# A change to a kernel

A Trainium2 kernel in raw Bass. Each change is traced through the code before it is run; then its result is given, and at the end why.

## The inputs

From the reference program:

~~~python
kernel_name = 'mk_decoder_preln_d1_seqx_r2_f0b5b6'
~~~

The reference program's inputs, by name, type and shape:

~~~text
x: float32 [2, 2048, 512]
ctx_1024: float32 [2, 77, 512]
L0_attn_W_q: float32 [512, 512]
L0_attn_W_k: float32 [512, 512]
L0_attn_W_v: float32 [512, 512]
L0_attn_W_o: float32 [512, 512]
L0_ffn_weights: float32 [512, 512]
L0_ffn_scale: float32 [512]
L0_ffn_bias: float32 [512]
~~~

## The kernel

This version passes the check below. Parts that the changes do not touch are left out, as marked.

~~~python
from contextlib import ExitStack
import numpy as np
import concourse.bass as bass
from concourse import mybir
F32 = mybir.dt.float32
F16 = mybir.dt.float16
ALU = mybir.AluOpType
ACT = mybir.ActivationFunctionType
AX_X = mybir.AxisListType.X
P = 128
B, S, D = 2, 2048, 512
H = 16
DK = D // H
T = 77
NTOK = B * S
CH = D // P
BLK = 512
TB = BLK // P
NBLK = NTOK // BLK
WS = 64.0
EPS = 1e-5
CLIP = 100.0
SM_SCALE = 1.0 / float(np.sqrt(np.float32(DK)))
KT = S // P
UQ = 1024
NU = B * H * S // UQ
NSTEP = NU * KT
SR = 3 * DK
MR = SR
AHEAD = 24
NP = 8
POOL_TILES = (0, 1, 3, 4, 6, 7, 9, 10, 12, 13)
UH = S // UQ
QT = UQ // P
KB = S // 512
HS = UH * KT
ITER = 2 * HS
UNITS = ITER // KT
TBLK = 256
def after(eng, sem, count):
    if isinstance(count, int) and count <= 0:
        return
    eng.wait_ge(sem, count)
def apart(eng, passed, *waits):
    for sem, c in waits:
        after(eng, sem, c)
    eng.sem_inc(passed)
def decoder_layer(nc, x, ctx_in, wq, wk, wv, wo, wf, fscale, fbias, ident_in, cos_in, sin_in, out):
    r_scr = nc.dram_tensor("r_scr", (2, UQ), F32, kind="Internal").ap()
    q_scr = nc.dram_tensor("q_scr", (B, 2, D, S), F16, kind="Internal").ap()
    k_scr = nc.dram_tensor("k_scr", (B, 2, D, S), F16, kind="Internal").ap()
    att_scr = nc.dram_tensor("att_scr", (B, D, S), F32, kind="Internal").ap()
# ... lines 53 to 55 left out
    with ExitStack() as top:
        def sb(name, shape, dt, st=top):
            return st.enter_context(nc.sbuf_tensor(name, shape, dt))
        def sem(name, st=top):
            return st.enter_context(nc.semaphore(name))
        ps = top.enter_context(nc.psum_tensor("ps", [P, 8, 512], F32))
        ident = sb("ident", [P, P], F32)
        v_all = sb("v_all", [P, B * H, KT, DK], F32)
        mxs = Maxima(sb, sem, ps, ident, q_scr, k_scr, top)
        project(nc, sb, sem, ps, ident, v_all, mxs, x_t, (wq, wk, wv), ident_in, cos_in, sin_in, q_scr, k_scr)
        wT = {"wo": sb("woT", [P, 2, CH, D], F16)}
        wfT = sb("wfT", [P, CH, D], F16)
        ctxT = sb("ctxT", [P, B, 2, CH, T], F16)
        ctxr = sb("ctxr", [T, B, 2, D], F16)
        fsc = sb("fsc", [P, D], F32)
        fbi = sb("fbi", [P, D], F32)
        late = late_weights(sb, sem, ps, wT, wfT, ctxT, ctxr, ident, fsc, fbi, ctx_in, wo, wf, fscale, fbias, top)
        attend(nc, sb, sem, ps, v_all, mxs, r_scr, att_scr, late)
        tail(nc, sb, sem, ps, wT, wfT, ctxT, ctxr, ident, fsc, fbi, x_s, att_scr, out_s)
class Weights:
    BANKS = (2, 3, 4, 5, 6, 7)
    def __init__(self, sb, sem, ps, ident, raw, dram, st):
        self.T = [sb(f"w{m}T", [P, 2, CH, D], F16, st) for m in "qkv"]
        self.ps, self.ident, self.raw, self.dram = ps, ident, raw, dram
        self.w_in = [sem(f"w_in{i}", st) for i in range(3)]
        self.turned = sem("w_turned", st)
        self.hi_done = sem("w_hi", st)
        self.lo_done = sem("w_lo", st)
    def in_order(self, m, a, pattern):
        return a.rearrange(pattern, e=2) if m < 2 else a
    def dst(self, m, c, half):
        return self.in_order(m, self.T[m][:, half, c, :], "p (e r) -> p e r")
    def src(self, m, c):
        return self.in_order(m, self.ps[:, self.bank(m, c), :], "p (r e) -> p e r")
    def bank(self, m, c):
        return self.BANKS[(CH * m + c) % len(self.BANKS)]
    def load(self, sp, m):
        sp.dma_start(self.raw[m], self.dram[m].rearrange("(o p) i -> p o i", p=P)).then_inc(self.w_in[m], 16)
    def turn(self, pe, m):
        pe.wait_ge(self.w_in[m], 16)
        for c in range(CH):
            j = CH * m + c
            after(pe, self.hi_done, j - len(self.BANKS) + 1)
            after(pe, self.lo_done, j - len(self.BANKS) + 1)
            for o in range(CH):
                ins = pe.transpose(self.ps[:, self.bank(m, c), o * P:(o + 1) * P], self.raw[m][:, o, c * P:(c + 1) * P],
                                   self.ident[:, :])
            ins.then_inc(self.turned, 1)
    def high(self, act, m):
        for c in range(CH):
            act.wait_ge(self.turned, CH * m + c + 1)
            act.activation(self.dst(m, c, 0), self.src(m, c), ACT.Copy, scale=WS).then_inc(self.hi_done, 1)
    def low(self, dve, m):
        for c in range(CH):
            dve.wait_ge(self.hi_done, CH * m + c + 1)
            dve.scalar_tensor_tensor(self.dst(m, c, 1), self.src(m, c), WS, self.dst(m, c, 0), ALU.mult, ALU.subtract)\
                .then_inc(self.lo_done, 1)
class late_weights:
    def __init__(self, sb, sem, ps, wT, wfT, ctxT, ctxr, ident, fsc, fbi, ctx_in, wo, wf, fscale, fbias, st):
        self.ps, self.wT, self.wfT, self.ctxT, self.ctxr, self.ident = ps, wT, wfT, ctxT, ctxr, ident
        self.fsc, self.fbi = fsc, fbi
        self.ctx_in, self.w_dram, self.fscale, self.fbias = ctx_in, (wo, wf), fscale, fbias
        self.sb, self.st = sb, st
        self.w_in = [sem(f"late_w_in{i}", st) for i in range(2)]
        self.c_in, self.sc_in = sem("c_in", st), sem("sc_in", st)
        self.signed = sem("signed", st)
        self.turned = sem("late_turned", st)
        self.hi_done, self.lo_done = sem("late_hi", st), sem("late_lo", st)
        self.c_hi = sem("c_hi", st)
        self.jobs = [("wo", c) for c in range(CH)] + [("ctx", b) for b in range(B)] + [("wf", c) for c in range(CH)]
        self.bank0, self.nbank = 0, 6
    def buffers(self, st):
        self.wraw = self.sb("late_wraw", [P, 2, CH, D], F32, st)
        self.craw = self.sb("craw", [T, B, D], F32, st)
    def bank(self, j):
        return self.bank0 + j % self.nbank
    def dst(self, j, half):
        m, c = self.jobs[j]
        if m == "wo":
            return self.wT["wo"][:, half, c, :]
        if m == "wf":
            return self.wfT[:, c, :]
        return self.ctxT[:, c, half, :, :]
    def src(self, j):
        bank = self.ps[:, self.bank(j), :]
        return bank.rearrange("p (c t) -> p c t", c=CH)[:, :, 0:T] if self.jobs[j][0] == "ctx" else bank
    def load(self, sp):
        for i, w in enumerate(self.w_dram):
            sp.dma_start(self.wraw[:, i, :, :], w.rearrange("(o p) i -> p o i", p=P)).then_inc(self.w_in[i], 16)
        sp.dma_start(self.craw[:, :, :], self.ctx_in.rearrange("b t d -> t b d")).then_inc(self.c_in, 16)
        for t, w in ((self.fsc, self.fscale), (self.fbi, self.fbias)):
            sp.dma_start(t[:, :], w.rearrange("(a d) -> a d", a=1).broadcast_to([P, D])).then_inc(self.sc_in, 16)
    def turn(self, pe):
        ps, ident = self.ps, self.ident
        for j, (m, c) in enumerate(self.jobs):
            if j == 0:
                pe.wait_ge(self.w_in[0], 16)
            elif m == "ctx":
                pe.wait_ge(self.c_in, 16)
            elif m == "wf":
                pe.wait_ge(self.signed, 1)
            if j >= self.nbank:
                pe.wait_ge(self.hi_done, j - self.nbank + 1)
                pe.wait_ge(self.lo_done, min(j - self.nbank, CH + B - 1) + 1)
            for o in range(CH):
                if m == "ctx":
                    ins = pe.transpose(ps[:, self.bank(j), o * P:o * P + T], self.craw[:, c, o * P:(o + 1) * P], ident[0:T, 0:T])
                else:
                    ins = pe.transpose(ps[:, self.bank(j), o * P:(o + 1) * P], self.wraw[:, 0 if m == "wo" else 1, o, c * P:(c + 1) * P],
                                       ident[:, :])
            ins.then_inc(self.turned, 1)
    def high(self, act):
        for j, (m, _) in enumerate(self.jobs):
            act.wait_ge(self.turned, j + 1)
            act.activation(self.dst(j, 0), self.src(j), ACT.Copy, scale=1.0 if m == "wf" else WS).then_inc(self.hi_done, 1)
    def early(self, act, dve):
        if act is not None:
            act.wait_ge(self.c_in, 16)
            for b in range(B):
                act.activation(self.ctxr[:, b, 0, :], self.craw[:, b, :], ACT.Copy, scale=WS).then_inc(self.c_hi, 1)
        if dve is not None:
            dve.wait_ge(self.w_in[1], 16)
            dve.tensor_scalar(self.wraw[:, 1, :, :], self.wraw[:, 1, :, :], 0.0, 0.5, ALU.is_ge, ALU.subtract).then_inc(self.signed, 1)
            for b in range(B):
                dve.wait_ge(self.c_hi, b + 1)
                dve.scalar_tensor_tensor(self.ctxr[:, b, 1, :], self.craw[:, b, :], WS, self.ctxr[:, b, 0, :], ALU.mult, ALU.subtract)
            dve.wait_ge(self.sc_in, 32)
            dve.tensor_scalar(self.fsc[:, :], self.fsc[:, :], 2.0, None, ALU.mult)
    def low(self, dve):
        for j, (m, _) in enumerate(self.jobs):
            if m != "wf":
                dve.wait_ge(self.hi_done, j + 1)
                dve.scalar_tensor_tensor(self.dst(j, 1), self.src(j), WS, self.dst(j, 0), ALU.mult, ALU.subtract).then_inc(self.lo_done, 1)
def project(nc, sb, sem, ps, ident, v_all, mxs, x_t, w_dram, ident_in, cos_in, sin_in, q_scr, k_scr):
    NT = 2 * CH
    with ExitStack() as st:
        cos = sb("cos", [P, S], F32, st)
        sin = sb("sin", [P, S], F32, st)
        xin = sb("xin", [P, 2, TB, D], F32, st)
# ... lines 195 to 203 left out
        EC, OS, OC, ES = range(4)
# ... lines 205 to 215 left out
        turned = sem("turned1", st)
# ... lines 217 to 221 left out
        prod_ok = sem("prod_ok", st)
# ... lines 223 to 230 left out
        def columns(o):
            return o // CH, (o % 2) * (D // 2) + (o % CH) // 2 * P
        def v_bank(t, last):
            return t % 2 if last else 6 + t % 2
        def beside(o, k):
            s = 2 * (o - 2) + k // 2
            return [(s, k % 2)] if 0 <= s < AHEAD else []
        TILES = NT + TB
        REST = range(TILES, AHEAD // 2 + 2)
# ... lines 240 to 245 left out
        with nc.Block() as block:
            @block.sync
            def _(sp):
                sp.dma_start(ident[:, :], ident_in).then_inc(id_in, 16)
                wt.load(sp, 0)
                sp.dma_start(xin[:, 0, :, :], x_t[0, 0]).then_inc(x_in[0], 16)
                wt.load(sp, 1)
                sp.dma_start(xin[:, 1, :, :], x_t[1, 0]).then_inc(x_in[1], 16)
                wt.load(sp, 2)
                sp.dma_start(cos[:, :], cos_in).then_inc(tab_in, 16)
                sp.dma_start(sin[:, :], sin_in).then_inc(tab_in, 16)
                def body(i, b):
                    n = 2 * i + b
                    for o in range(NT):
                        g = NT * n + o
                        m, c0 = columns(o)
                        scr = (q_scr, k_scr)[m]
                        for half, ok in ((0, phi), (1, plo)):
                            sp.wait_ge(ok, g + 1)
                            sp.dma_start(scr[b, half, c0:c0 + P, bass.ds(i * BLK, BLK)],
                                         pair[:, o % 2, half, :]).then_inc(stored[o % 2], 16)
                def load(i, b):
                    n = 2 * i + b
                    sp.wait_ge(normed, TB * (n - 1))
                    sp.dma_start(xin[:, b, :, :], x_t[b, i]).then_inc(x_in[b], 16)
                with sp.Fori(0, NBLK // 2 - 1) as i:
                    for b in range(B):
                        load(i + 1, b)
                        body(i, b)
                body(NBLK // 2 - 1, 0)
                for o in range(2):
                    sp.wait_ge(stored[o], 16 * NT * (NBLK - 1))
                mxs.load(sp, 0, 0, 0)
                mxs.load(sp, 0, 0, 1)
                body(NBLK // 2 - 1, 1)
                mxs.store_max(sp, (0, 0))
                sp.wait_ge(mxs.m_in[0], 16)
                for o in range(2):
                    sp.wait_ge(stored[o], 16 * NT * NBLK)
# ... lines 285 to 300 left out
                def normalise(i, b, t):
                    n = 2 * i + b
                    dve.wait_ge(rstd_ok, n + 1)
                    after(dve, turned, CH * n)
                    dve.tensor_scalar(xh[:, t, :], xin[:, b, t, :], mv[:, t, 0:1], rstd[:, t:t + 1],
                                      ALU.subtract, ALU.mult).then_inc(normed, 1)
# ... lines 307 to 312 left out
                def low(i, b):
                    n = 2 * i + b
                    for c in range(CH):
                        dve.wait_ge(xhi, CH * n + c + 1)
                        dve.tensor_tensor(xT[:, b, 1, c, :], ps[:, c % 2, :], xT[:, b, 0, c, :], ALU.subtract).then_inc(xlo, 1)
# ... lines 318 to 381 left out
            def _(pe):
                def turn(i, b):
                    n = 2 * i + b
                    pe.wait_ge(normed, TB * (n + 1))
                    for c in range(CH):
                        g = CH * n + c
                        after(pe, xhi, g - 1)
                        after(pe, xlo, g - 1)
                        for t in range(TB):
                            ins = pe.transpose(ps[:, c % 2, t * P:(t + 1) * P], xh[:, t, c * P:(c + 1) * P], ident[:, :])
                        ins.then_inc(turned, 1)
                def three(dst, lhs, rhs, between=None):
# ... lines 394 to 400 left out
                    return ins
                def multiply(i, b, last=False):
                    n = 2 * i + b
                    def between(o):
                        return (lambda c: first_maxima(o, c)) if last else None
# ... lines 406 to 434 left out
                wt.turn(pe, 2)
                pe.wait_ge(wt.hi_done, 3 * CH)
                pe.wait_ge(wt.lo_done, 3 * CH)
                multiply(0, 0)
                with pe.Fori(1, NBLK // 2) as i:
# ... lines 440 to 448 left out
            def _(act):
                def root(i, b):
                    n = 2 * i + b
                    act.wait_ge(var_ok, n + 1)
                    act.activation(std[:, :], var[:, :], ACT.Sqrt).then_inc(std_ok, 1)
                def high(i, b):
                    n = 2 * i + b
                    after(act, vps, TB * (n - 1))
                    for c in range(CH):
                        act.wait_ge(turned, CH * n + c + 1)
                        act.activation(xT[:, b, 0, c, :], ps[:, c % 2, :], ACT.Copy).then_inc(xhi, 1)
                def split(g, o):
                    act.wait_ge(ro_ok, g + 1)
                    if not (isinstance(g, int) and g < 2):
                        act.wait_ge(stored[o % 2], 16 * (g - o % 2))
                    act.activation(pair[:, o % 2, 0, :], prod[:, o // 2 % 2, (EC, OC)[o % 2], :], ACT.Copy).then_inc(phi, 1)
                def evacuate(i, b, following, last=False):
                    n = 2 * i + b
                    for o in range(NT):
                        g = NT * n + o
                        act.wait_ge(proj, g + 1)
                        after(act, prod_ok, 3 * (NT // 2 * n + o // 2 - 1))
                        after(act, ec_ok, NT // 2 * n + o // 2 - 1)
                        act.activation(raw[:, o % 4, :], ps[:, 2 + o % 2, :], ACT.Copy, scale=1.0 / WS).then_inc(raw_ok, 1)
                        if o >= 2:
                            split(g - 2, o - 2)
                        if o == 6 and following:
                            root(*following)
                    for t in range(TB):
                        act.wait_ge(vps, TB * n + t + 1)
                        act.activation(v_all[:, b * H:(b + 1) * H, i * TB + t, :],
                                       ps[:, v_bank(t, last), :].rearrange("p (h d) -> p h d", h=H), ACT.Copy, scale=1.0 / WS).then_inc(v_ok, 1)
                        if t < 2:
                            split(NT * (n + 1) - 2 + t, NT - 2 + t)
                wt.high(act, 0)
                root(0, 0)
                high(0, 0)
                wt.high(act, 1)
                root(0, 1)
                high(0, 1)
                wt.high(act, 2)
                evacuate(0, 0, (1, 0))
                def two(i, last):
                    high(i, 0)
                    evacuate(i - 1, 1, (i, 1))
                    high(i, 1)
                    evacuate(i, 0, None if last else (i + 1, 0))
                with act.Fori(1, NBLK // 2 - 1) as i:
                    two(i, False)
                two(NBLK // 2 - 1, True)
                evacuate(NBLK // 2 - 1, 1, None, True)
            @block.gpsimd
            def _(pool):
                pool.wait_ge(tab_in, 32)
                def body(i, b):
                    n = 2 * i + b
                    for o in range(0, NT, 2):
                        g, q = NT * n + o, NT // 2 * n + o // 2
                        even, odd = raw[:, o % 4, :], raw[:, o % 4 + 1, :]
                        apart(pool, pool_passed, (raw_ok, g + 1), (ro_ok, g - 2))
                        pool.tensor_tensor(prod[:, o // 2 % 2, ES, :], even, sin[:, bass.ds(i * BLK, BLK)], ALU.mult).then_inc(prod_ok, 1)
                        apart(pool, pool_passed, (raw_ok, g + 2), (phi, g - 2), (plo, g - 2))
                        pool.tensor_tensor(prod[:, o // 2 % 2, OS, :], odd, sin[:, bass.ds(i * BLK, BLK)], ALU.mult).then_inc(prod_ok, 1)
                        pool.tensor_tensor(prod[:, o // 2 % 2, OC, :], odd, cos[:, bass.ds(i * BLK, BLK)], ALU.mult).then_inc(prod_ok, 1)
                loop(pool, body)
def head_of(s):
    return (s // HS) % 2
def exists(it, s):
    return not (isinstance(it, int) and ITER * it + s >= NSTEP)
class Maxima:
    BANKS = (4, 5, 7)
    TURN_AT = 4
    def __init__(self, sb, sem, ps, ident, q_scr, k_scr, st):
        self.ps, self.ident, self.q_scr, self.k_scr = ps, ident, q_scr, k_scr
        self.qs = sb("qs", [MR + 1, 2, S], F16, st)
        self.ks = sb("ks", [MR + 1, 2, S], F16, st)
        self.rmax = sb("rmax", [P, QT, KB], F32, st)
        self.m8 = sb("m8", [P, QT], F32, st)
        self.mrow = sb("mrow", [QT, P], F16, st)
        self.qk_in = [sem(f"qk_in{i}", st) for i in range(2)]
        self.mx = sem("mx", st)
        self.md = sem("md", st)
        self.m_all = sem("m_all", st)
        self.m_t = sem("m_t", st)
        self.m_r = sem("m_r", st)
        self.m_in = [sem(f"m_in{i}", st) for i in range(2)]
    def bank(self, i):
        return self.BANKS[(i + (i >= self.TURN_AT)) % 3]
    def load(self, sp, b, i, par):
        EH = DK // 2
# ... lines 539 to 544 left out
    def store_max(self, sp, v):
        it, w = v
        u = 4 * it + w
        par, uh = w // UH, w % UH
        sp.wait_ge(self.m_r, u + 1)
        sp.dma_start(self.qs[MR:MR + 1, par, uh * UQ:(uh + 1) * UQ], self.mrow[:, :]).then_inc(self.m_in[par], 16)
    def scores(self, pe, it, s, j):
        if not exists(it, s):
            return
        par, uh, k = head_of(s), (s // KT) % UH, s % KT
        if s % HS == 0 and j == 0:
            pe.wait_ge(self.qk_in[par], 192 * (it + 1 + (0 if s < ITER else 1)))
        idx = 2 * k + j
        qt, kb = idx // KB, idx % KB
        u = UNITS * it + s // KT
        if idx == self.TURN_AT + 2:
            after(pe, self.m_r, u)
        if idx in (self.TURN_AT, self.TURN_AT + 1):
            after(pe, self.md, 2 * KT * u + idx - 1)
        else:
            after(pe, self.md, 2 * KT * u + idx - 2)
        q0 = uh * UQ + qt * P
        pe.matmul(self.ps[:, self.bank(idx), :], self.qs[0:SR, par, q0:q0 + P], self.ks[0:SR, par, kb * 512:(kb + 1) * 512],
                  start=True, stop=True).then_inc(self.mx, 1)
    def turn_max(self, pe, it, s):
        if s % KT != self.TURN_AT // 2 - 1:
            return
        v = 4 * it + s // KT
        if isinstance(v, int) and (v == 0 or v > NU):
            return
        pe.wait_ge(self.m_all, v)
        after(pe, self.md, 2 * KT * v + (self.TURN_AT - 2 if exists(it, s) else 0))
        pe.transpose(self.ps[0:QT, self.BANKS[self.TURN_AT % 3], 0:P], self.m8[:, :], self.ident[:, :]).then_inc(self.m_t, 1)
    def reduce(self, dve, it, s, j):
        if not exists(it, s):
            return
        a = ITER * it + s
        u = 4 * it + s // KT
        idx = 2 * (s % KT) + j
        if idx == 0:
            after(dve, self.m_all, u)
        dve.wait_ge(self.mx, 2 * a + j + 1)
        dve.tensor_reduce(self.rmax[:, idx // KB, idx % KB:idx % KB + 1], self.ps[:, self.bank(idx), :], AX_X, ALU.max).then_inc(self.md, 1)
        if idx == 2 * KT - 1:
            dve.wait_ge(self.md, 2 * a + 2)
            after(dve, self.m_t, u)
            dve.tensor_reduce(self.m8[:, :], self.rmax[:, :, :], AX_X, ALU.max).then_inc(self.m_all, 1)
    def negate(self, dve, it, s):
        if s % KT != self.TURN_AT // 2 - 1:
            return
        v = 4 * it + s // KT
        if isinstance(v, int) and (v == 0 or v > NU):
            return
        dve.wait_ge(self.m_t, v)
        q = s // KT - 2
        if q >= 0:
            dve.wait_ge(self.m_in[q // UH], 16 * (UH * it + q % UH + 1))
        dve.tensor_scalar(self.mrow[:, :], self.ps[0:QT, self.BANKS[self.TURN_AT % 3], 0:P], -1.0, None, ALU.mult).then_inc(self.m_r, 1)
def attend(nc, sb, sem, ps, v_all, mxs, r_scr, att_scr, late):
    QB = UQ // 4
    NPA = len(POOL_TILES) - 1
    NHEAD = B * H
    qs, ks = mxs.qs, mxs.ks
    with ExitStack() as st:
# ... lines 609 to 617 left out
        on = sb("on", [P, QB], F32, st)
        init = sem("init", st)
        v_copied = sem("v_copied", st)
        sc = sem("sc", st)
        ex = sem("ex", st)
# ... lines 623 to 628 left out
        r8_out = sem("r8_out", st)
        rb_in = sem("rb_in", st)
        on_ok = sem("on_ok", st)
        at_out = sem("at_out", st)
        passed = sem("passed", st)
        SC, OV = 0, 6
        def sweep(eng, step):
            for s in range(ITER):
                step(0, s)
            with eng.Fori(1, NHEAD // 2 - 1) as it:
                for s in range(ITER):
                    step(it, s)
            for s in range(ITER):
                step(NHEAD // 2 - 1, s)
        def adds(tiles, it, s):
            upto = sum(1 for k in tiles if k <= s % KT)
            return (len(tiles) - 1) * (UNITS * it + s // KT) + (max(1, upto - 1) if upto else 0)
        with nc.Block() as block:
            @block.gpsimd
            def _(pool):
                pool.memset(ones[:, :], 1.0).then_inc(init, 1)
                pool.wait_ge(init, 1)
                pool.memset(ks[MR:MR + 1, :, :], 1.0).then_inc(init, 1)
                pool.wait_ge(init, 2)
                def step(it, s):
                    k, u = s % KT, UNITS * it + s // KT
                    if k in POOL_TILES[1:]:
                        n = POOL_TILES.index(k)
                        pool.wait_ge(ex, ITER * it + s + 1)
                        acc = psum_p[:, (s // KT) % 2, :]
                        if n == 1:
                            after(pool, rs_all, u - 1)
                            first = pr[:, (s - k + POOL_TILES[0]) % NP, :]
                        else:
                            after(pool, ps_p, NPA * u + n - 1)
                            first = acc
                        pool.tensor_tensor(acc, first, pr[:, s % NP, :], ALU.add).then_inc(ps_p, 1)
                sweep(pool, step)
            @block.sync
            def _(sp):
                def invert(u, p):
                    sp.wait_ge(od_ok, u + 1)
                    sp.dma_start(d8[:, :], od[0:P:DK, p, QB:2 * QB]).then_inc(d8_in, 16)
                    sp.wait_ge(r8_ok, u + 1)
                    sp.dma_start(r_scr[p].rearrange("(p e) -> p e", p=P), r8[:, :]).then_inc(r8_out, 16)
                    sp.wait_ge(r8_out, 16 * (u + 1))
                    for j in range(4):
                        sp.dma_start(rb[j * DK:(j + 1) * DK, :],
                                     r_scr[p:p + 1, j * QB:(j + 1) * QB].broadcast_to([DK, QB])).then_inc(rb_in, 16)
                def store_att(b, i, w):
                    u = UNITS * (H // 2 * b + i) + w
                    par, uh = w // UH, w % UH
                    invert(u, w % 2)
                    sp.wait_ge(on_ok, u + 1)
                    for j in range(4):
                        q0 = uh * UQ + j * QB
                        sp.dma_start(att_scr[b, bass.ds((2 * i + par) * DK, DK), q0:q0 + QB],
                                     on[j * DK:(j + 1) * DK, :]).then_inc(at_out, 16)
                late.load(sp)
                def heads(b, i, last):
                    base = H // 2 * b + i
                    nb, ni = (b + 1, 0) if isinstance(i, int) and i + 1 == H // 2 else (b, i + 1)
                    mxs.store_max(sp, (base, 1))
                    store_att(b, i, 0)
                    mxs.store_max(sp, (base, 2))
                    if not last:
                        sp.wait_ge(sc, ITER * base + HS)
                        mxs.load(sp, nb, ni, 0)
                    store_att(b, i, 1)
                    mxs.store_max(sp, (base, 3))
                    store_att(b, i, 2)
                    if not last:
                        mxs.store_max(sp, (base + 1, 0))
                        sp.wait_ge(sc, ITER * base + 2 * HS)
                        mxs.load(sp, nb, ni, 1)
                    store_att(b, i, 3)
                for b in range(B):
                    with sp.Fori(0, H // 2 - 1) as i:
                        heads(b, i, False)
                    heads(b, H // 2 - 1, b == B - 1)
                sp.wait_ge(at_out, 64 * NU)
            @block.tensor
            def _(pe):
                pe.wait_ge(init, 2)
                def scores(it, s):
                    g = ITER * it + s
                    par, uh, k = head_of(s), (s // KT) % UH, s % KT
                    if k == 0:
                        pe.wait_ge(mxs.m_in[par], 16 * (UH * it + uh + 1))
                    after(pe, ex, g - 1)
                    for j in range(2):
                        q0 = uh * UQ + j * 512
                        ins = pe.matmul(ps[:, SC + 2 * (s % 2) + j, :], ks[:, par, k * P:(k + 1) * P], qs[:, par, q0:q0 + 512],
                                        start=True, stop=True)
                    ins.then_inc(sc, 1)
                def values(it, s):
                    g = ITER * it + s
                    par, k = head_of(s), s % KT
                    if s % HS == 0:
                        pe.wait_ge(v_copied, 2 * it + par + 1)
                    if k == 0:
                        after(pe, od_ok, UNITS * it + s // KT)
                    pe.wait_ge(ex, g + 1)
                    for j in range(4):
                        ins = pe.matmul(ps[DK * j:DK * j + DK, OV, 0:QB], vh[:, par, k, :], pr[:, s % NP, j * QB:(j + 1) * QB],
                                        start=(k == 0), stop=(k == KT - 1), skip_group_check=True,
                                        tile_position=(0, DK * j))
                    if k not in POOL_TILES:
                        ins = row_sums(pr[:, s % NP, :])
                    ins.then_inc(pv, 1)
                    up = (s // KT) % 2
                    if k == KT - 1:
                        pe.wait_ge(ps_p, adds(POOL_TILES, it, s))
                        row_sums(psum_p[:, up, :]).then_inc(rs_all, 1)
                def row_sums(p):
                    for j in range(4):
                        ins = pe.matmul(ps[DK * j:DK * j + DK, OV, QB:2 * QB], ones[:, :], p[:, j * QB:(j + 1) * QB],
                                        start=False, stop=False, skip_group_check=True, tile_position=(0, DK * j))
                    return ins
                def step(it, s):
                    scores(it, s)
                    sa = s + AHEAD
                    mxs.scores(pe, it, sa, 0)
                    if s >= 1:
                        values(it, s - 1)
                    elif not (isinstance(it, int) and it == 0):
                        values(it - 1, ITER - 1)
                    mxs.scores(pe, it, sa, 1)
                    mxs.turn_max(pe, it, sa)
                sweep(pe, step)
                values(NHEAD // 2 - 1, ITER - 1)
                pe.wait_ge(ex, NSTEP)
                pe.wait_ge(mxs.md, 2 * NSTEP)
                late.turn(pe)
            @block.scalar
            def _(act):
                def evacuate(u, p):
                    act.wait_ge(rs_all, u)
                    after(act, on_ok, u - 2)
                    act.activation(od[:, p, :], ps[:, OV, :], ACT.Copy).then_inc(od_ok, 1)
                def copy(it, par):
                    apart(act, passed, (pv, HS * (2 * it + par - 1)))
                    act.activation(vh[:, par, :, :], v_all[:, 2 * it + par, :, :], ACT.Copy).then_inc(v_copied, 1)
                def step(it, s):
                    g = ITER * it + s
                    act.wait_ge(sc, g + 1)
                    after(act, pv, g - NP + 1)
                    if (s - NP) % KT in POOL_TILES:
                        after(act, ps_p, adds(POOL_TILES, it, s - NP))
                    act.activation(pr[:, s % NP, :], ps[:, SC + 2 * (s % 2):SC + 2 * (s % 2) + 2, :].rearrange("p a n -> p (a n)"),
                                   ACT.Exp, scale=SM_SCALE).then_inc(ex, 1)
                    if s % KT == 0 and not (isinstance(it, int) and g == 0):
                        evacuate(UNITS * it + s // KT, (s // KT - 1) % 2)
                    if s % HS == 11:
                        if s < HS:
                            copy(it, 1)
                        elif not (isinstance(it, int) and it == NHEAD // 2 - 1):
                            copy(it + 1, 0)
                copy(0, 0)
                late.early(act, None)
                sweep(act, step)
                evacuate(NU, 1)
                late.high(act)
            @block.vector
            def _(dve):
                def invert(it, w):
                    u = UNITS * it + w + 1
                    dve.wait_ge(d8_in, 16 * u)
                    after(dve, r8_out, 16 * (u - 1))
                    dve.reciprocal(r8[:, :], d8[:, :]).then_inc(r8_ok, 1)
                def normalise(it, w):
                    u = UNITS * it + w + 1
                    dve.wait_ge(rb_in, 64 * u)
                    after(dve, at_out, 64 * (u - 1))
                    dve.tensor_tensor(on[:, :], od[:, w % 2, 0:QB], rb[:, :], ALU.mult).then_inc(on_ok, 1)
                def step(it, s):
                    for j in range(2):
                        mxs.reduce(dve, it, s + AHEAD, j)
                    mxs.negate(dve, it, s + AHEAD)
                    for at, do in ((5, invert), (9, normalise)):
                        if s % KT == at:
                            if s >= KT:
                                do(it, s // KT - 1)
                            elif not (isinstance(it, int) and it == 0):
                                do(it - 1, UNITS - 1)
                late.early(None, dve)
                sweep(dve, step)
                invert(NHEAD // 2 - 1, 3)
                late.low(dve)
                normalise(NHEAD // 2 - 1, 3)
def tail(nc, sb, sem, ps, wT, wfT, ctxT, ctxr, ident, fsc, fbi, x_s, att_scr, out_s):
    TT = TBLK // P
    NB = NTOK // TBLK
    G = 4
    HC = CH // 2
    with ExitStack() as st:
# ... lines 825 to 844 left out
        turned = {g: sem(f"turned_{g}", st) for g in "BD"}
# ... lines 846 to 858 left out
        A_BANK, C_BANK, D_BANK, H_BANK = 6, 4, 4, 0
        T_BANK = {"D": 0, "B": 2}
        SPLITS = ((0, 0), (1, 0), (0, 1))
        class Slot:
            def __init__(self, k, r):
                self.k, self.r = k, r
# ... lines 865 to 878 left out
        with nc.Block() as block:
            @block.sync
            def _(sp):
                def load_attention(sl, off):
                    if blk := sl.block(off):
                        m, b, i, _ = blk
                        after(sp, a_hi, m - 1)
                        after(sp, a_lo, m - 1)
                        sp.dma_start(aT[:, b, :, :], att_scr[b].rearrange("(c p) s -> p c s", p=P)[:, :, bass.ds(i * TBLK, TBLK)])\
                            .then_inc(a_in[b], 16)
                def load_x(sl, off):
                    if blk := sl.block(off):
                        m, b, i, _ = blk
                        after(sp, taken["A"], TT * (m - 1))
                        sp.dma_start(xin[:, b, :, :], x_s[b, i]).then_inc(x_in[b], 16)
                def store(sl):
                    if blk := sl.block(3):
                        m, b, i, _ = blk
                        sp.wait_ge(final, TT * (m + 1))
                        sp.dma_start(out_s[b, i], y[:, b, :, :]).then_inc(o_out[b], 16)
                def body(sl):
                    load_attention(sl, -2)
                    load_x(sl, -2)
                    store(sl)
                for r in range(2):
                    load_attention(Slot(0, r), 0)
                    load_x(Slot(0, r), 0)
                slots(sp, body)
                for b in range(2):
                    sp.wait_ge(o_out[b], 16 * NB // 2)
            @block.tensor
            def _(pe):
                def turn(g, sl, off, src, k):
                    if not (blk := sl.block(off)):
                        return
                    m = blk[0]
                    pe.wait_ge(normed[k], TT * (m + 1))
                    if g == "D":
                        pe.wait_ge(g_ok, min(m + 2, NB) if isinstance(m, int) else m + 2)
                    after(pe, t_lo[g], HC * m)
                    for c in range(CH):
                        for t in range(TT):
                            o = (c % 2) * TBLK + t * P
                            ins = pe.transpose(ps[:, T_BANK[g] + c // 2, o:o + P], src[:, t, c * P:(c + 1) * P], ident[:, :])
                        if c % 2:
                            ins.then_inc(turned[g], 1)
                def tiles(g, bank, m, terms):
                    for t in range(TT):
# ... lines 927 to 964 left out
            def _(act):
                def attention(sl, off):
                    if not (blk := sl.block(off)):
                        return
                    m, b, i, _ = blk
                    act.wait_ge(a_in[b], 16 * (i + 1))
                    after(act, tile["A"], TT * (m - 1))
                    act.activation(aP[:, b, 0, :, :], aT[:, b, :, :], ACT.Copy).then_inc(a_hi, 1)
                def high(g, sl, off, dst):
                    if not (blk := sl.block(off)):
                        return
                    for c in range(HC):
                        act.wait_ge(turned[g], HC * blk[0] + c + 1)
                        act.activation(dst[:, 0, 2 * c:2 * c + 2, :], ps[:, T_BANK[g] + c, :].rearrange("p (a t) -> p a t", a=2),
                                       ACT.Copy).then_inc(t_hi[g], 1)
                def root(k, sl, off):
                    if not (blk := sl.block(off)):
                        return
                    act.wait_ge(var_ok[k], blk[0] + 1)
                    act.activation(std[:, k, :], var[:, k, :], ACT.Sqrt).then_inc(std_ok[k], 1)
                def body(sl):
                    high("D", sl, 3, xT2)
                    high("B", sl, 1, xT1)
                    root(1, sl, 2)
                    attention(sl, -1)
                    root(0, sl, 0)
                    if blk := sl.block(1):
                        m = blk[0]
                        act.wait_ge(h_ok, m + 1)
                        after(act, g_lo, m)
                        act.activation(gf[:, :], ps[0:T, H_BANK, 0:TBLK], ACT.Gelu_apprx_tanh, scale=1.0 / WS).then_inc(g_ok, 1)
                        act.wait_ge(g_ok, m + 1)
                        act.activation(gT[:, 0, :], gf[:, :], ACT.Copy).then_inc(g_hi, 1)
                attention(Slot(0, 0), 0)
                slots(act, body)
            @block.vector
            def _(dve):
                def low(g, sl, off, dst):
                    if not (blk := sl.block(off)):
                        return
                    for c in range(HC):
                        dve.wait_ge(t_hi[g], HC * blk[0] + c + 1)
                        dve.tensor_tensor(dst[:, 1, 2 * c:2 * c + 2, :], ps[:, T_BANK[g] + c, :].rearrange("p (a t) -> p a t", a=2),
                                          dst[:, 0, 2 * c:2 * c + 2, :], ALU.subtract).then_inc(t_lo[g], 1)
                def norm(k, g, m, ring, dst, turned_g):
                    dve.wait_ge(taken[g], TT * (m + 1))
                    for t in range(TT):
                        dve.bn_stats(stat[:, k, t, :], xr[:, ring, t, :]).then_inc(stats[k], 1)
                    apart(dve, dve_passed, (stats[k], TT * (m + 1)), (normed[k], TT * m))
                    for t in range(TT):
                        dve.bn_aggr(mv[:, k, t, :], stat[:, k, t, :]).then_inc(aggr[k], 1)
                    dve.wait_ge(aggr[k], TT * (m + 1))
                    dve.tensor_scalar(var[:, k, :], mv[:, k, :, 1], EPS, None, ALU.add).then_inc(var_ok[k], 1)
                    dve.wait_ge(std_ok[k], m + 1)
                    dve.reciprocal(rstd[:, k, :], std[:, k, :]).then_inc(rstd_ok[k], 1)
                    dve.wait_ge(rstd_ok[k], m + 1)
                    after(dve, turned[turned_g], HC * m)
                    for t in range(TT):
                        dve.tensor_scalar(dst[:, t, :], xr[:, ring, t, :], mv[:, k, t, 0:1], rstd[:, k, t:t + 1],
                                          ALU.subtract, ALU.mult).then_inc(normed[k], 1)
                def body(sl):
                    low("D", sl, 3, xT2)
                    low("B", sl, 1, xT1)
                    if blk := sl.block(2):
                        m, b, i, ring = blk
                        for t in range(TT):
                            dve.wait_ge(tile["C"], TT * m + t + 1)
                            dve.scalar_tensor_tensor(xr[:, ring, t, :], ps[:, C_BANK + t, :], 1.0 / WS, xr[:, ring, t, :],
                                                     ALU.mult, ALU.add).then_inc(taken["C"], 1)
                        norm(1, "C", m, ring, xh2, "D")
                    if blk := sl.block(0):
                        m, b, i, ring = blk
                        dve.wait_ge(x_in[b], 16 * (i + 1))
                        after(dve, final, TT * (m - G + 1))
                        for t in range(TT):
                            dve.wait_ge(tile["A"], TT * m + t + 1)
                            dve.scalar_tensor_tensor(xr[:, ring, t, :], ps[:, A_BANK + t, :], 1.0 / WS, xin[:, b, t, :],
                                                     ALU.mult, ALU.add).then_inc(taken["A"], 1)
                        norm(0, "A", m, ring, xh1, "B")
                    if blk := sl.block(3):
                        m, b, i, _ = blk
                        after(dve, o_out[b], 16 * i)
                        for t in range(TT):
                            dve.wait_ge(tile["D"], TT * m + t + 1)
                            dve.tensor_tensor(y[:, b, t, :], ps[:, D_BANK + t, :], fsc[:, :], ALU.mult).then_inc(taken["D"], 1)
                    if blk := sl.block(1):
                        dve.wait_ge(g_hi, blk[0] + 1)
                        dve.tensor_tensor(gT[:, 1, :], gf[:, :], gT[:, 0, :], ALU.subtract).then_inc(g_lo, 1)
                slots(dve, body)
            @block.gpsimd
            def _(pool):
                def attention(sl, off):
                    if not (blk := sl.block(off)):
                        return
                    m, b = blk[:2]
                    pool.wait_ge(a_hi, m + 1)
                    pool.tensor_tensor(aP[:, b, 1, :, :], aT[:, b, :, :], aP[:, b, 0, :, :], ALU.subtract).then_inc(a_lo, 1)
                def body(sl):
                    attention(sl, -1)
                    if blk := sl.block(3):
                        m, b, i, ring = blk
                        for t in range(TT):
                            n = TT * m + t
                            pool.wait_ge(taken["D"], n + 1)
                            pool.tensor_tensor(y[:, b, t, :], y[:, b, t, :], fbi[:, :], ALU.add).then_inc(biased, 1)
                            apart(pool, pool_passed, (biased, n + 1))
                            pool.tensor_scalar(y[:, b, t, :], y[:, b, t, :], CLIP, -CLIP, ALU.min, ALU.max).then_inc(clipped, 1)
                            pool.wait_ge(clipped, n + 1)
                            pool.tensor_tensor(y[:, b, t, :], y[:, b, t, :], xr[:, ring, t, :], ALU.add).then_inc(final, 1)
                attention(Slot(0, 0), 0)
                slots(pool, body)
_INS = ["x", "ctx_1024", "L0_attn_W_q", "L0_attn_W_k", "L0_attn_W_v", "L0_attn_W_o",
# ... lines 1077 to 1079 left out
    ident = np.eye(P, dtype=f)
# ... lines 1081 to 1083 left out
def kernel(**inputs):
# ... lines 1085 to 1088 left out
    for name in _INS:
        a = np.ascontiguousarray(inputs[name])
        arrays[f"in_{name}"] = a
        args.append(nc.dram_tensor(f"in_{name}", a.shape, mybir.dt.from_np(a.dtype), kind="ExternalInput").ap())
    for name, a in _constants().items():
        arrays[f"const_{name}"] = a
        args.append(nc.dram_tensor(f"const_{name}", a.shape, mybir.dt.from_np(a.dtype), kind="ExternalInput").ap())
    args.append(nc.dram_tensor("out_0", (B, S, D), F32, kind="ExternalOutput").ap())
# ... lines 1097 to 1100 left out
~~~

## The check

Each version is built for the chip and then run in the instruction-level simulator with its race detector on. The run must end, and the outputs must be finite and agree with the reference within bounds. A version can fail by a data race, a semaphore race, a deadlock, NaN or inf, wrong values, a read of memory that it has not written, or a refusal by the build. The simulator fills memory that was never written with NaN and refuses most reads of bytes that still belong to an earlier tile. The race detector takes semaphore waits and drains, with what follows from them, as order. Queue order serves between TensorE's matmuls and transposes, except in the row-tile case below; on another engine it does not order a compute instruction's write after an earlier compute instruction's read, whatever the distance. It also counts as data races, when nothing orders them, two engines on one PSUM bank and 32-partition quadrant, reads included; two matmuls from different row tiles of one tiling mode into one bank and quadrant; and two Pool instructions in which different Q7 cores both read or both write the same 16 partitions, the cores being counted from each operand's start partition. A wait on an engine's compute instruction covers its earlier compute instructions. Most reads of SBUF or PSUM bytes last written under another tensor's name are refused, padding included.

## Change 1, to the kernel above

~~~diff
--- before.py
+++ after.py
@@ -69,7 +69,7 @@
         ctxr = sb("ctxr", [T, B, 2, D], F16)
         fsc = sb("fsc", [P, D], F32)
         fbi = sb("fbi", [P, D], F32)
-        late = late_weights(sb, sem, ps, wT, wfT, ctxT, ctxr, ident, fsc, fbi, ctx_in, wo, wf, fscale, fbias, top)
+        late = LateWeights(sb, sem, ps, wT, wfT, ctxT, ctxr, ident, fsc, fbi, ctx_in, wo, wf, fscale, fbias, top)
         attend(nc, sb, sem, ps, v_all, mxs, r_scr, att_scr, late)
         tail(nc, sb, sem, ps, wT, wfT, ctxT, ctxr, ident, fsc, fbi, x_s, att_scr, out_s)
 class Weights:
@@ -110,7 +110,7 @@
             dve.wait_ge(self.hi_done, CH * m + c + 1)
             dve.scalar_tensor_tensor(self.dst(m, c, 1), self.src(m, c), WS, self.dst(m, c, 0), ALU.mult, ALU.subtract)\
                 .then_inc(self.lo_done, 1)
-class late_weights:
+class LateWeights:
     def __init__(self, sb, sem, ps, wT, wfT, ctxT, ctxr, ident, fsc, fbi, ctx_in, wo, wf, fscale, fbias, st):
         self.ps, self.wT, self.wfT, self.ctxT, self.ctxr, self.ident = ps, wT, wfT, ctxT, ctxr, ident
         self.fsc, self.fbi = fsc, fbi
@@ -123,12 +123,12 @@
         self.hi_done, self.lo_done = sem("late_hi", st), sem("late_lo", st)
         self.c_hi = sem("c_hi", st)
         self.jobs = [("wo", c) for c in range(CH)] + [("ctx", b) for b in range(B)] + [("wf", c) for c in range(CH)]
-        self.bank0, self.nbank = 0, 6
+        self.banks = Maxima.BANKS
     def buffers(self, st):
         self.wraw = self.sb("late_wraw", [P, 2, CH, D], F32, st)
         self.craw = self.sb("craw", [T, B, D], F32, st)
     def bank(self, j):
-        return self.bank0 + j % self.nbank
+        return self.banks[j % len(self.banks)]
     def dst(self, j, half):
         m, c = self.jobs[j]
         if m == "wo":
@@ -145,47 +145,43 @@
         sp.dma_start(self.craw[:, :, :], self.ctx_in.rearrange("b t d -> t b d")).then_inc(self.c_in, 16)
         for t, w in ((self.fsc, self.fscale), (self.fbi, self.fbias)):
             sp.dma_start(t[:, :], w.rearrange("(a d) -> a d", a=1).broadcast_to([P, D])).then_inc(self.sc_in, 16)
-    def turn(self, pe):
-        ps, ident = self.ps, self.ident
-        for j, (m, c) in enumerate(self.jobs):
-            if j == 0:
-                pe.wait_ge(self.w_in[0], 16)
-            elif m == "ctx":
-                pe.wait_ge(self.c_in, 16)
-            elif m == "wf":
-                pe.wait_ge(self.signed, 1)
-            if j >= self.nbank:
-                pe.wait_ge(self.hi_done, j - self.nbank + 1)
-                pe.wait_ge(self.lo_done, min(j - self.nbank, CH + B - 1) + 1)
-            for o in range(CH):
-                if m == "ctx":
-                    ins = pe.transpose(ps[:, self.bank(j), o * P:o * P + T], self.craw[:, c, o * P:(o + 1) * P], ident[0:T, 0:T])
-                else:
-                    ins = pe.transpose(ps[:, self.bank(j), o * P:(o + 1) * P], self.wraw[:, 0 if m == "wo" else 1, o, c * P:(c + 1) * P],
-                                       ident[:, :])
-            ins.then_inc(self.turned, 1)
-    def high(self, act):
-        for j, (m, _) in enumerate(self.jobs):
-            act.wait_ge(self.turned, j + 1)
-            act.activation(self.dst(j, 0), self.src(j), ACT.Copy, scale=1.0 if m == "wf" else WS).then_inc(self.hi_done, 1)
-    def early(self, act, dve):
-        if act is not None:
-            act.wait_ge(self.c_in, 16)
-            for b in range(B):
-                act.activation(self.ctxr[:, b, 0, :], self.craw[:, b, :], ACT.Copy, scale=WS).then_inc(self.c_hi, 1)
-        if dve is not None:
-            dve.wait_ge(self.w_in[1], 16)
-            dve.tensor_scalar(self.wraw[:, 1, :, :], self.wraw[:, 1, :, :], 0.0, 0.5, ALU.is_ge, ALU.subtract).then_inc(self.signed, 1)
-            for b in range(B):
-                dve.wait_ge(self.c_hi, b + 1)
-                dve.scalar_tensor_tensor(self.ctxr[:, b, 1, :], self.craw[:, b, :], WS, self.ctxr[:, b, 0, :], ALU.mult, ALU.subtract)
-            dve.wait_ge(self.sc_in, 32)
-            dve.tensor_scalar(self.fsc[:, :], self.fsc[:, :], 2.0, None, ALU.mult)
-    def low(self, dve):
-        for j, (m, _) in enumerate(self.jobs):
-            if m != "wf":
-                dve.wait_ge(self.hi_done, j + 1)
-                dve.scalar_tensor_tensor(self.dst(j, 1), self.src(j), WS, self.dst(j, 0), ALU.mult, ALU.subtract).then_inc(self.lo_done, 1)
+    def turn(self, pe, j):
+        m, c = self.jobs[j]
+        if j == 0:
+            pe.wait_ge(self.w_in[0], 16)
+        elif m == "ctx":
+            pe.wait_ge(self.c_in, 16)
+        elif m == "wf":
+            pe.wait_ge(self.signed, 1)
+        last = j - len(self.banks)
+        after(pe, self.hi_done, last + 1)
+        after(pe, self.lo_done, min(last, CH + B - 1) + 1)
+        for o in range(CH):
+            if m == "ctx":
+                ins = pe.transpose(self.ps[:, self.bank(j), o * P:o * P + T], self.craw[:, c, o * P:(o + 1) * P], self.ident[0:T, 0:T])
+            else:
+                ins = pe.transpose(self.ps[:, self.bank(j), o * P:(o + 1) * P],
+                                   self.wraw[:, 0 if m == "wo" else 1, o, c * P:(c + 1) * P], self.ident[:, :])
+        ins.then_inc(self.turned, 1)
+    def high(self, act, j):
+        act.wait_ge(self.turned, j + 1)
+        act.activation(self.dst(j, 0), self.src(j), ACT.Copy, scale=1.0 if self.jobs[j][0] == "wf" else WS).then_inc(self.hi_done, 1)
+    def low(self, dve, j):
+        if self.jobs[j][0] != "wf":
+            dve.wait_ge(self.hi_done, j + 1)
+            dve.scalar_tensor_tensor(self.dst(j, 1), self.src(j), WS, self.dst(j, 0), ALU.mult, ALU.subtract).then_inc(self.lo_done, 1)
+    def ctx_high(self, act):
+        act.wait_ge(self.c_in, 16)
+        for b in range(B):
+            act.activation(self.ctxr[:, b, 0, :], self.craw[:, b, :], ACT.Copy, scale=WS).then_inc(self.c_hi, 1)
+    def early(self, dve):
+        dve.wait_ge(self.w_in[1], 16)
+        dve.tensor_scalar(self.wraw[:, 1, :, :], self.wraw[:, 1, :, :], 0.0, 0.5, ALU.is_ge, ALU.subtract).then_inc(self.signed, 1)
+        for b in range(B):
+            dve.wait_ge(self.c_hi, b + 1)
+            dve.scalar_tensor_tensor(self.ctxr[:, b, 1, :], self.craw[:, b, :], WS, self.ctxr[:, b, 0, :], ALU.mult, ALU.subtract)
+        dve.wait_ge(self.sc_in, 32)
+        dve.tensor_scalar(self.fsc[:, :], self.fsc[:, :], 2.0, None, ALU.mult)
 def project(nc, sb, sem, ps, ident, v_all, mxs, x_t, w_dram, ident_in, cos_in, sin_in, q_scr, k_scr):
     NT = 2 * CH
     with ExitStack() as st:
@@ -499,6 +495,7 @@
                 evacuate(NBLK // 2 - 1, 1, None, True)
             @block.gpsimd
             def _(pool):
+                pool.memset(mxs.ks[MR:MR + 1, :, :], 1.0).then_inc(mxs.row_ok, 1)
                 pool.wait_ge(tab_in, 32)
                 def body(i, b):
                     n = 2 * i + b
@@ -525,6 +522,7 @@
         self.rmax = sb("rmax", [P, QT, KB], F32, st)
         self.m8 = sb("m8", [P, QT], F32, st)
         self.mrow = sb("mrow", [QT, P], F16, st)
+        self.row_ok = sem("row_ok", st)
         self.qk_in = [sem(f"qk_in{i}", st) for i in range(2)]
         self.mx = sem("mx", st)
         self.md = sem("md", st)
@@ -632,6 +630,12 @@
         at_out = sem("at_out", st)
         passed = sem("passed", st)
         SC, OV = 0, 6
+        def late_job(it, s):
+            r = s - (ITER - AHEAD)
+            if not isinstance(it, int) or it != NHEAD // 2 - 1 or r < 0:
+                return None, False
+            j = (r - 3) // 2
+            return (j if r >= 3 and r % 2 and j < len(late.jobs) else None), r == 0
         def sweep(eng, step):
             for s in range(ITER):
                 step(0, s)
@@ -648,8 +652,6 @@
             def _(pool):
                 pool.memset(ones[:, :], 1.0).then_inc(init, 1)
                 pool.wait_ge(init, 1)
-                pool.memset(ks[MR:MR + 1, :, :], 1.0).then_inc(init, 1)
-                pool.wait_ge(init, 2)
                 def step(it, s):
                     k, u = s % KT, UNITS * it + s // KT
                     if k in POOL_TILES[1:]:
@@ -709,7 +711,8 @@
                 sp.wait_ge(at_out, 64 * NU)
             @block.tensor
             def _(pe):
-                pe.wait_ge(init, 2)
+                pe.wait_ge(init, 1)
+                pe.wait_ge(mxs.row_ok, 1)
                 def scores(it, s):
                     g = ITER * it + s
                     par, uh, k = head_of(s), (s // KT) % UH, s % KT
@@ -755,11 +758,14 @@
                         values(it - 1, ITER - 1)
                     mxs.scores(pe, it, sa, 1)
                     mxs.turn_max(pe, it, sa)
+                    j, _ = late_job(it, s)
+                    if j is not None:
+                        if j == 0:
+                            pe.wait_ge(mxs.md, 2 * NSTEP)
+                            pe.wait_ge(mxs.m_r, NU)
+                        late.turn(pe, j)
                 sweep(pe, step)
                 values(NHEAD // 2 - 1, ITER - 1)
-                pe.wait_ge(ex, NSTEP)
-                pe.wait_ge(mxs.md, 2 * NSTEP)
-                late.turn(pe)
             @block.scalar
             def _(act):
                 def evacuate(u, p):
@@ -784,11 +790,14 @@
                             copy(it, 1)
                         elif not (isinstance(it, int) and it == NHEAD // 2 - 1):
                             copy(it + 1, 0)
+                    j, start = late_job(it, s)
+                    if start:
+                        late.ctx_high(act)
+                    if j is not None:
+                        late.high(act, j)
                 copy(0, 0)
-                late.early(act, None)
                 sweep(act, step)
                 evacuate(NU, 1)
-                late.high(act)
             @block.vector
             def _(dve):
                 def invert(it, w):
@@ -805,16 +814,19 @@
                     for j in range(2):
                         mxs.reduce(dve, it, s + AHEAD, j)
                     mxs.negate(dve, it, s + AHEAD)
+                    j, start = late_job(it, s)
+                    if start:
+                        late.early(dve)
+                    if j is not None:
+                        late.low(dve, j)
                     for at, do in ((5, invert), (9, normalise)):
                         if s % KT == at:
                             if s >= KT:
                                 do(it, s // KT - 1)
                             elif not (isinstance(it, int) and it == 0):
                                 do(it - 1, UNITS - 1)
-                late.early(None, dve)
                 sweep(dve, step)
                 invert(NHEAD // 2 - 1, 3)
-                late.low(dve)
                 normalise(NHEAD // 2 - 1, 3)
 def tail(nc, sb, sem, ps, wT, wfT, ctxT, ctxr, ident, fsc, fbi, x_s, att_scr, out_s):
     TT = TBLK // P
~~~

### Trace

**Step 1. The hunks.**
- The class is renamed to `LateWeights`.
- `banks = Maxima.BANKS` = (4, 5, 7) replaces banks 0..5.
- `turn`, `high` and `low` now take one job `j`. `early` splits into `ctx_high` (ACT) and `early` (DVE). Semaphores: `w_in`, `c_in`, `signed`, `turned`, `hi_done`, `lo_done`, `c_hi`, `sc_in`.
- The memset of `ks[MR:MR+1]` moves to Pool in `project`, with a new semaphore `row_ok`.
- `late_job(it, s)` is new.
- Pool in `attend` loses the second memset and `wait_ge(init, 2)`.
- PE waits `init` 1 and `row_ok` 1.
- PE runs the late turns inside the sweep. The waits on `ex`/`md` after the sweep go, and waits on `md`/`m_r` appear at j = 0.
- The ACT and DVE late work moves into the last sweep iteration.

**Step 2. Constants.** KT = 16, UH = 2, HS = 32, ITER = 64, UNITS = 4, NU = 2·16·2048/1024 = 64, NSTEP = 1024. The last `it` is 15, an int, run by the third loop of `sweep`. There are 10 jobs: 0..3 wo, 4..5 ctx, 6..9 wf.

r = s − 40, so `start` holds at s = 40. Job j runs at r = 3 + 2j: s = 43, 45, …, 61. r = 23 gives j = 10, which `j < len(late.jobs)` rejects. In the `Fori` iterations `it` is not an int, and at it = 0 the test `it != 15` holds; both return `(None, False)`. Each job is issued once per engine.

**Step 3. Are banks 4, 5, 7 free at s = 43?** `exists(15, sa)` needs 960 + sa < 1024, so the last maxima step is s = 39 (sa = 63). `md` increments twice per existing step and reaches 2048 = `2 * NSTEP`, which is the value waited on.

`turn_max` fires where sa % 16 == 1. At sa = 65 (s = 41), v = 60 + 4 = 64. That is not greater than NU, so the transpose writes `BANKS[4 % 3]` = bank 5. `negate` at DVE step 41 reads it and makes the 64th increment of `m_r`, for v = 1..64. At sa = 81, v = 65 > NU and the function returns. `pe.wait_ge(mxs.m_r, NU)` at j = 0 therefore covers the last DVE read of bank 5.

`scores` uses banks 0..3 and `values` uses bank 6 (`OV`), so neither overlaps the late banks.

**Step 4. Bank rotation.** Banks by j: 4, 5, 7, 4, 5, 7, 4, 5, 7, 4.
- j = 0..2: `last` = −3..−1, so both counts are ≤ 0 and `after` skips them.
- j = 3: hi ≥ 1, lo ≥ 1, covering job 0 in bank 4.
- j = 6: hi ≥ 4, lo ≥ 4, covering job 3.
- j = 8: hi ≥ 6, lo ≥ 6, covering job 5.
- j = 9: hi ≥ 7, lo ≥ min(6, 5) + 1 = 6. Job 6 is wf and has no low half; `lo_done` tops out at 6.

The Trainium skill, "PSUM — Partial Sum Buffer", states that two engines reading one bank and quadrant collide. `high` waits `turned ≥ j+1` and `low` waits `hi_done ≥ j+1`, so PE, ACT and DVE touch each bank in turn.

**Step 5. Do the transposes disturb the open group in bank 6?** The same page gives the zero region as the bank that holds the output. The transposes write only banks 4, 5 and 7, so the written-bits of bank 6 stay as they are.

Is there a row-tile conflict? The ctx transpose uses `ident[0:T, 0:T]` from partition 0. It follows job j−3 in its bank through `turned` → `hi_done` → the PE wait. Jobs 0..2 follow the maxima matmuls through `mx` → `md` and `m_t` → `m_r`. Semaphores order all of these pairs.

Do the ctx reads hit unwritten columns? `src` reads `[:, :, 0:T]` of each 128-wide chunk, which is exactly the `o*P:o*P+T` written.

**Step 6. Deadlock at s = 40..43?**
- DVE step 40: `early` waits `w_in[1]` and `sc_in` (from `late.load` at the start of the SP stream) and `c_hi`.
- `c_hi` comes from ACT step 40, which needs `sc ≥ 1001` from PE step 40. PE steps up to 40 need `md`/`m_r` values from DVE steps ≤ 39. ACT's `evacuate` at s = 32 (u = 62) needs `on_ok ≥ 60`, made at DVE step 9 of it = 15.
- `scores` at k = 0 waits `m_in`. At s = 48 this is `m_in[1] ≥ 16·32`, from `store_max(15, 3)`, which waits `m_r ≥ 64` (DVE step 41). SP issues it after `store_att(…, 1)`, which needs `on_ok ≥ 62`, from `normalise(15, 1)` at DVE step 41.
- DVE step 41: `negate` needs `m_t ≥ 64` from PE step 41 and `m_in[1] ≥ 16·31` (q = 2), from `store_max(15, 2)`, issued earlier. `normalise` needs `od_ok ≥ 62` from ACT step 32.
- PE step 43 needs only DVE step 41.

Every wait points to an earlier step.

**Step 7. Deadlock at s = 43..61?** ACT `high(j)` at step s needs the PE turn at the end of PE step s. That step contains `values(s−1)`, which waits `ex` of ACT step s−1, and the turn needs hi/lo of step s−6. DVE `low(j)` needs ACT step s.

At s = 53 (j = 5), DVE runs `low` and then `invert(15, 2)`, which needs `od_ok ≥ 63` from ACT step 48. ACT `evacuate` at s = 48 (u = 63) needs `on_ok ≥ 61`, from DVE step 25. At s = 55, `signed ≥ 1` comes from DVE step 40. The final `evacuate(64)` needs `on_ok ≥ 62`. No cycle forms.

**Step 8. The moved memset.** MR = 96, so the write covers partition 96 of `ks`. `Maxima` is built on `top` before `project`, so `ks` exists under the same name.

Does a DMA of `mxs.load` write row 96? The body of `load` is left out. `scores` of `Maxima` reads only `ks[0:SR]`, rows 0..95. In the old code, row 96 was written once and read across all heads, which fits loads that leave it alone.

The reader `ks[:, par, …]` in `attend` is ordered by `pe.wait_ge(mxs.row_ok, 1)`. `row_ok` has one increment and lives on `top`.

**Step 9. The memset's Pool neighbour.** The next Pool instruction is `pool.tensor_tensor(prod[…, ES, :], even, sin…)` over 128 partitions. The check counts cores from each operand's start partition. The memset writes partitions 96.. as core 0, while the multiply writes the same group as core 6.

Between them stand `wait_ge(tab_in, 32)` and `apart(…, (raw_ok, g+1), (ro_ok, g−2))`. Neither waits on `row_ok`. Does `raw_ok ≥ 1` follow from the memset? It comes from ACT after `proj`, from PE, from DMA loads and DVE. No printed line in `project` waits on `row_ok`; its only waiter is PE in `attend`. `sem_inc(passed)` is an increment, not a drain.

The old code closed this pair with `pool.wait_ge(init, 2)` after the memset, and `wait_ge(init, 1)` before it. The move drops that wait. The Trainium skill, "GPSIMD Engine Reference", warns that consecutive Pool instructions are no barrier between cores. Both instructions write the group 96..111 from different cores with nothing ordering them. `loop` is left out; its printed arguments are `(pool, body)` only.

**Step 10. The remaining places.** The `fsc` and `ctxr` low writes carry no increment. Later DVE instructions follow them, and SP waits `at_out`, which follows `on_ok`. `wfT` job 9 is written at ACT step 61, before `od_ok` 64, which SP's final chain waits on. No SBUF is added.

**Step 11. Forecast.** The late-job interleave closes on `md ≥ 2048`, `m_r ≥ 64` and the hi/lo rotation. The open fault is the Pool memset at partition 96 against the first 128-partition Pool write. It exists on every schedule and is met in the first trips of `project`, before any changed `attend` code runs. The expected result is a data race under the Q7-core rule.

Verdict before the run: it fails with a data race (chance of passing: 14 in 100).

### Result

The version failed with a data race.

~~~text
RaceCondition: Serialization hazard (Pool instruction with Q7 core 0 writing SBUF partitions 96-111 then Pool instruction with Q7 core 6 writing SBUF partitions 96-111): the earlier instruction is Pool instruction #5 and engine Pool is only synchronized with Pool instructions through #4 when the current instruction issues; two Q7 cores both reading, or both writing, the same 16 SBUF partitions at the same time can corrupt data and hang the Pool engine (seen on trn2 hardware). Make the Pool engine wait for the earlier instruction's completion before it issues the current one.
Earlier instruction:
I-2834 :  PL Memset out=[dt.float16@ks_set+393216:[[4096, 1], [1, 4096]]] mode=Const constant=15360  update:S[row_ok]++1
Current instruction:
I-2838 :  PL TensorTensor out=[dt.float32@prod_set+1536:[[4096, 128], [1, 512]]] in=[dt.float32@raw_set:[[2048, 128], [1, 512]], dt.float32@sin_set:[[2048, 128], [1, 512]]] op=AluOpType.mult  update:S[prod_ok]++1
~~~

## Trying a fix

Step 9 found this fault: Pool instruction #5, the `Memset` with `S[row_ok]++1`, writes partitions 96-111 on core 0, and the `TensorTensor` into `prod_set` on core 6. Pool itself must wait for `row_ok` ≥ 1; directly after the memset, one wait covers every later multiply.

~~~diff
--- before.py
+++ after.py
@@ -497,4 +497,5 @@
             def _(pool):
                 pool.memset(mxs.ks[MR:MR + 1, :, :], 1.0).then_inc(mxs.row_ok, 1)
+                pool.wait_ge(mxs.row_ok, 1)
                 pool.wait_ge(tab_in, 32)
                 def body(i, b):
~~~

The wait makes Pool hold its first multiply until the memset has finished. The memset waits for nothing printed and `row_ok` gets exactly one increment, so no cycle forms, and the later PE wait for 1 still holds. No space is added. The remaining risk is a second fault in the late jobs of the last sweep iteration, never reached by the failed run; their bank rotation and counts recount cleanly. Chance of passing: 88 in 100.

The patched version passed the check.

The run confirms that one wait on `row_ok` closes the reported pair and that the late jobs of the last sweep iteration pass behind it; the patched version was not run on a chip. The patch cures the fault and gives up only overlap of the memset with Pool's later work. "Pool itself must wait" is too strong: the check also takes a drain as order. After the `tab_in` wait would serve equally.

## Why change 1 failed

The rule that decides the case comes from the check: two Pool instructions may not both read, or both write, one 16-partition group from different Q7 cores without order (here both write), and each core is counted from its operand's start partition. The tensors differ, so no byte is shared.

Before the change the memset stood in `attend`, after all the multiplies of `project`, and `pool.wait_ge(init, 2)` closed it against the adds that followed.

The message says that such a pair can corrupt data and hang the Pool engine, as seen on trn2 hardware.

The trace in hindsight. Step 9 decided it and found the pair and its cores. Its cited warning concerns stale reads; the rule for two writes is the check's. Its sentence "The old code closed this pair" is false: there the memset and `pool.wait_ge(init, 2)` stood in `attend`, after the multiplies of `project`, and the wait closed the memset against the first add of `attend`.

Step 6 has two false statements. "PE step 43 needs only DVE step 41": it also waits `ex` ≥ 1003 (ACT step 42) and `w_in[0]` ≥ 16. "Every wait points to an earlier step": DVE step 40 waits on ACT step 40, and DVE step 41 on PE step 41.

Left-out lines carried step 3 (the `m_r` increment for v = 1 and the `md` increments of the first `AHEAD` steps), step 8 (`load`) and step 9 (`loop`, `proj`). The trace named no second fault. The patched version keeps the late-job interleave, and its pass settles those doubts for the simulator.

To carry over. When a Pool instruction is moved beside Pool instructions whose operands start at other partitions, find the 16-partition groups that different cores both read or both write, and check that a wait by Pool or a drain orders each such pair. A wait on its semaphore by another engine does not order it against the next Pool instruction, unless Pool in turn waits on something that follows that wait.
